# A change to a kernel

A Trainium2 kernel in raw Bass. Each change is traced through the code before it is run; then its result is given, and at the end why.

## The inputs

From the reference program:

~~~python
kernel_name = 'mk_flamingo_gated_d2_seqx_r8_1c8099'
~~~

The reference program's inputs, by name, type and shape:

~~~text
x: float32 [8, 128, 128]
ctx_1024: float32 [8, 128, 128]
mask_BxS2_bf0: bool [8, 128]
g_xattn: float32 [2]
g_ffn: float32 [2]
L0_xattn_Wq: float32 [128, 1024]
L0_xattn_Wk: float32 [128, 1024]
L0_xattn_Wv: float32 [128, 1024]
L0_xattn_Wo: float32 [1024, 128]
L0_xattn_bo: float32 [128]
L0_ffn_gate_w: float32 [12, 128]
L0_ffn_expert_bias: float32 [12]
L0_ffn_w1: float32 [8, 256, 128]
L0_ffn_w2: float32 [8, 128, 256]
L1_xattn_Wq: float32 [128, 128]
L1_xattn_bq: float32 [128]
L1_xattn_Wk: float32 [128, 128]
L1_xattn_bk: float32 [128]
L1_xattn_Wv: float32 [128, 128]
L1_xattn_bv: float32 [128]
L1_xattn_Wo: float32 [128, 128]
L1_xattn_bo: float32 [128]
L1_ffn_router_w: float32 [128, 8]
L1_ffn_router_b: float32 [8]
L1_ffn_routed_w1: float32 [8, 128, 64]
L1_ffn_routed_w3: float32 [8, 128, 64]
L1_ffn_routed_w2: float32 [8, 64, 128]
L1_ffn_shared_w1: float32 [2, 128, 64]
L1_ffn_shared_w3: float32 [2, 128, 64]
L1_ffn_shared_w2: float32 [2, 64, 128]
~~~

## The kernel

This version passes the check below. Parts that the changes do not touch are left out, as marked.

~~~python
import math
from contextlib import ExitStack
import numpy as np
import concourse.bass as bass
from concourse import mybir
F32 = mybir.dt.float32
F32R = mybir.dt.float32r
BF16 = mybir.dt.bfloat16
U8 = mybir.dt.uint8
ALU = mybir.AluOpType
ACT = mybir.ActivationFunctionType
X = mybir.AxisListType.X
P = 128
B = 8
T = B * P
HALF = T // 2
# ... lines 17 to 35 left out
def ring_order():
    uses = [("k", 0, 0), ("k", 0, 1), ("t", 0, 0), ("v", 0, 0), ("q", 0, 0), ("q", 0, 1), ("v", 0, 1)]
    for u in range(UNITS):
        s = u // 2 + 1
        if s < STEPS:
            uses += ([("k", s, 0), ("q", s, 0), ("k", s, 1)] if u % 2 == 0 else
                     [("q", s, 1), ("v", s, 0), ("v", s, 1)])
        uses += {4: [("t", 0, 1)], 12: [("t", 1, 0)], 13: [("l", 0, 0)], 14: [("k1", 0), ("k1", 1)],
                 15: [("v1", 0), ("v1", 1)]}.get(u, [])
# ... lines 45 to 56 stand in the diff
        if pair1(n) < C1 - 1:
            uses.append(("b", n))
        uses += {2: [("l", 1, 1)], 4: [("g", 1)]}.get(n, [])
# ... lines 60 to 68 stand in the diff
def build(nc, x, ctxT, mask, g_x, g_f, w0, wo0, bo0, gw0, gb0, f0w1, f0w2,
          wqk1, bqk1, wv1, bv1, wo1, bo1, gw1, gb1, f1w13, f1w2,
          ident, causal, k_rows, zeros, pairs, rev0, rev1, out):
    with ExitStack() as ctx:
        def sb(name, shape, dt=F32):
            return ctx.enter_context(nc.sbuf_tensor(name, shape, dt))
        def sem(name):
            return ctx.enter_context(nc.semaphore(name))
        x_sb = sb("x_sb", [P, B, P])
# ... lines 78 to 96 left out
        xn = sb("xn", [P, B, P])
        xnT = sb("xnT", [P, HALF])
        xnT_hi = sb("xnT_hi", [P, T], F32R)
        xnT_lo = sb("xnT_lo", [P, T], F32R)
# ... lines 101 to 110 left out
        q1s = arena_r[:, 0:4 * T].rearrange("p (i t) -> p i t", i=4)
# ... lines 112 to 134 left out
        q1_hi = sb("q1_hi", [P, HALF], F32R)
        q1_lo = sb("q1_lo", [P, HALF], F32R)
# ... lines 137 to 145 left out
        gate0 = sb("gate0", [P, B, E0])
        gate1 = sb("gate1", [P, HB, 2, 32])
        wzero = sb("wzero", [P, B])
        gateT = q1_hi
# ... lines 150 to 156 left out
        f1_r = sb("f1_r", [P, 2, 2 * C1 * P], F32R)
        f1_hi, f1_lo = f1_r[:, 0], f1_r[:, 1]
        k1_hi, k1_lo = f1_r[:, 0, 0:T], f1_r[:, 1, 0:T]
# ... lines 160 to 168 stand in the diff
            return slice(HB * h, HB * (h + 1))
        def batch(b):
            return slice(P * b, P * (b + 1))
# ... lines 172 to 175 left out
        def area(*name):
            return MB if name in SPARE else SLOT[AREA[name] % 3]
        in_x = [sem("in_x0"), sem("in_x1")]
        in_ctx = [sem("in_ctx0"), sem("in_ctx1")]
        in_id, in_mask, in_misc, in_r0, in_f0, in_f0w2, in_wo, in_w1, in_wv1, in_r1, in_f1, in_f1w2 = (
            sem(n) for n in ("in_id", "in_mask", "in_misc", "in_r0", "in_f0", "in_f0w2", "in_wo", "in_w1", "in_wv1",
                             "in_r1", "in_f1", "in_f1w2"))
        in_rows = sem("in_rows")
        in_w0 = [sem("in_w0a"), sem("in_w0b")]
        consts, ctx_hi, ctx_lo, mask_done, tanh_done, bog_done, bqk_done = (
            sem(n) for n in ("consts", "ctx_hi", "ctx_lo", "mask_done", "tanh_done", "bog_done", "bqk_done"))
        w_first = sem("w_first")
        w_hi, w_lo, f0_his, f0_los, f1_his, f1_los, w1_his, w1_los = (
            sem(n) for n in ("w_hi", "w_lo", "f0_his", "f0_los", "f1_his", "f1_los", "w1_his", "w1_los"))
        full = [sem("full0"), sem("full1")]
        logit_in = sem("logit_in")
        q_ready, k_ready, v_ready = sem("q_ready"), sem("k_ready"), sem("v_ready")
        scores, masked, maxed, shifted, turned, expd, o_full, o_sum, o_done = (
            sem(n) for n in ("scores", "masked", "maxed", "shifted", "turned", "expd", "o_full", "o_sum", "o_done"))
        stat, rstds, normed_, hi_, lo_, flat_, biased, res = (
            sem(n) for n in ("stat", "rstd", "xn", "xhi", "xlo", "xflat", "biased", "res"))
        diff, ediff, gated = ([sem(f"{n}{i}") for i in range(2)] for n in ("diff", "ediff", "gated"))
        h_full, hid_done, y_full, added = (sem(n) for n in ("h_full", "hid_done", "y_full", "added"))
        k1_his, k1_los, v1_done, v1_clear, v1_pad, k_moved = (
# ... lines 200 to 208 stand in the diff
        gate_clear = sem("gate_clear")
        gate_hi, gate_lo, pairs_done, in_pairs = sem("gate_hi"), sem("gate_lo"), sem("pairs_done"), sem("in_pairs")
        h1_full, silu1, up1, y1_full = (sem(n) for n in ("h1_full", "silu1", "up1", "y1_full"))
        fin, stored = sem("fin"), sem("stored")
        order = {e: [sem(f"{e}_order"), 0] for e in ("dve", "pool")}
        def link(eng, name, ins):
# ... lines 215 to 217 left out
            eng.wait_ge(c[0], c[1])
        def ring(name):
            return MB[:, USE[name] % 2, :]
        def wait_full(eng, name):
            eng.wait_ge(full[USE[name] % 2], USE[name] // 2 + 1)
        def ring_read(kind, a, b=0):
            return {"k": (k_ready, 2 * a + b + 1), "q": (q_ready, 2 * a + b + 1), "v": (v_ready, 2 * a + b + 1),
                    "t": (lo_, nth(a, b)), "l": (logit_in, nth(a, b)),
# ... lines 226 to 232 stand in the diff
        def wait_area(eng, *name):
            if name in SPARE:
                for r in range(2):
                    wait_full(eng, ("a", SPARE.index(name), r))
            else:
# ... lines 238 to 246 stand in the diff
            def spread(dst, src, n, s):
                sp.dma_start(dst, src.rearrange("(a t) -> a t", a=1).to_broadcast([P, n])).then_inc(s, 16)
            xt = x.rearrange("b t d -> t b d")
            sp.dma_start(x_sb[:, seqs(0), :], xt[:, seqs(0), :]).then_inc(in_x[0], 16)
            sp.dma_start(w0_raw[:, 0], w0[0]).then_inc(in_w0[0], 16)
            sp.dma_start(id_sb[:], ident).then_inc(in_id, 16)
            sp.dma_start(causal_sb[:], causal).then_inc(in_mask, 16)
            spread(mask_u8[:], mask, T, in_mask)
            sp.dma_start(x_sb[:, seqs(1), :], xt[:, seqs(1), :]).then_inc(in_x[1], 16)
            sp.dma_start(ctx_f[:, half(1)], ctxT[:, half(1)]).then_inc(in_ctx[1], 16)
            sp.dma_start(w0_raw[:, 1], w0[1]).then_inc(in_w0[1], 16)
            sp.dma_start(k_rows_sb[:], k_rows).then_inc(in_rows, 16)
# ... lines 259 to 262 left out
            for g in range(2, G):
                sp.wait_ge(*((w_first, 2) if g == 2 else (w_lo, 2)))
                sp.dma_start(w0_raw[:, g % 2], w0[g]).then_inc(in_w0[g % 2], 16)
            sp.dma_start(wo_sb[:], wo0.rearrange("c p n -> p c n")).then_inc(in_wo, 16)
            sp.dma_start(gw_sb[0][:], gw0).then_inc(in_r0, 16)
            spread(gb_sb[0][:], gb0, E0, in_r0)
            spread(rev_sb[0][:], rev0, E0, in_r0)
            sp.dma_start(ew_raw[:].rearrange("p (e n) -> p e n", e=E0F), f0w1.rearrange("e p n -> p e n")
                         ).then_inc(in_f0, 16)
            sp.dma_start(f0_w2[:].rearrange("p e c n -> p e (c n)"), f0w2.rearrange("e p n -> p e n")
                         ).then_inc(in_f0w2, 16)
            sp.dma_start(w1_raw[:], wqk1).then_inc(in_w1, 16)
            sp.dma_start(bqk_raw[:], bqk1).then_inc(in_w1, 16)
            sp.dma_start(wv1_sb[:], wv1).then_inc(in_wv1, 16)
            spread(bv1_sb[:], bv1, P, in_wv1)
            sp.dma_start(wo1_sb[:], wo1).then_inc(in_wv1, 16)
            sp.dma_start(gw_sb[1][:], gw1).then_inc(in_r1, 16)
            spread(gb_sb[1][:], gb1, E1, in_r1)
            spread(rev_sb[1][:], rev1, E1, in_r1)
            def send_heads(dram, c, src, sent):
                sp.dma_start(dram.rearrange("i (j r) t -> (i j) r t", j=4)[:, DH1 * c:DH1 * (c + 1), :], src.bitcast(F32)
                             ).then_inc(sent, 16)
            def place_heads(dst, dram, moved):
# ... lines 286 to 293 stand in the diff
            sp.wait_ge(k1_los, 2)
            for c, src in enumerate((k1_hi, k1_lo, k1_hi)):
                send_heads(k_dram, c, src, k_sent)
            sp.wait_ge(k_sent, 48)
            place_heads(k1s, k_dram, k_moved)
            sp.wait_ge(f0_los, 4)
            sp.dma_start(ew_raw[:, 0:2 * P * C1].rearrange("p (e n) -> p e n", e=C1), f1w13.rearrange("e p n -> p e n")
                         ).then_inc(in_f1, 16)
# ... lines 302 to 316 stand in the diff
                sp.dma_start(ot[:, 2 * k:2 * k + 2, :], xn[:, 2 * k:2 * k + 2, :]).then_inc(stored, 16)
            sp.wait_ge(stored, 64)
        @block.gpsimd
        def _(pool):
# ... lines 321 to 330 left out
            def split_w0(gr, part):
                sl = slice(0, 512) if part == 0 else slice(512, 768)
# ... lines 333 to 354 left out
            def normalise1(b):
                pool.wait_ge(o_sum1, 3 * (b + 1))
                g.tensor_tensor(oT1[:, batch(b)], o_sb[:, b % 2, 0:P], R1[:, b % 2], ALU.mult).then_inc(o_done1, 1)
# ... lines 358 to 363 left out
            g.memset(k1_lo.bitcast(F32), 0.0).then_inc(row_made, 1)
# ... lines 365 to 373 left out
            hooks = {0: [lambda: split_w0(2, 0), lambda: split_w0(2, 1)],
# ... lines 375 to 388 left out
            hooks = {0: [lambda: add_bias(2, 1)], 4: [lambda: split_f1(0), lambda: split_f1(1)],
# ... lines 390 to 400 left out
        def _(act):
            sc = nc.scalar
            def split_ctx(h):
                act.wait_ge(in_ctx[h], 16)
                sc.activation(ctxT_hi[:, half(h)], ctx_f[:, half(h)], ACT.Copy).then_inc(ctx_hi, 1)
            def split_w0(gr, part):
                sl = slice(0, 512) if part == 0 else slice(512, 768)
                act.wait_ge(in_w0[gr % 2], 16 * (gr // 2 + 1))
                sc.activation(w0_hi[:, gr, sl], w0_raw[:, gr % 2, sl], ACT.Copy).then_inc(w_hi, 1)
            def split_f0(piece):
                sl = slice(512 * piece, 512 * (piece + 1))
                act.wait_ge(in_f0, 16)
                sc.activation(f0_hi[:, sl], ew_raw[:, sl], ACT.Copy).then_inc(f0_his, 1)
            def split_f1(piece):
                sl = slice(320 * piece, 320 * (piece + 1))
                act.wait_ge(in_f1, 16)
                if piece == 0:
                    act.wait_ge(k_sent, 48)
                sc.activation(f1_hi[:, sl], ew_raw[:, sl], ACT.Copy).then_inc(f1_his, 1)
# ... lines 420 to 424 left out
            def xnT_hi_copy(n, h):
                name = ("t", n, h)
                wait_full(act, name)
                sc.activation(xnT_hi[:, half(h)], ring(name), ACT.Copy).then_inc(hi_, 1)
# ... lines 429 to 435 left out
            def keys0(s, p):
# ... lines 437 to 440 left out
                ins = sc.activation(kT[:, s % 2, p, :], ring(name), ACT.Copy)
                ins.then_inc(k_ready, 1)
            def values0(s, w):
# ... lines 444 to 447 left out
                ins = sc.activation(v0[:, s % 2, 2 * w:2 * w + 2, :], ring(name).rearrange("p (b n) -> p b n", b=2),
                                    ACT.Copy)
                ins.then_inc(v_ready, 1)
            def exp0(u, b):
                act.wait_ge(turned, 2 * u + b + 1)
                if u:
                    act.wait_ge(o_full, u)
                sc.activation(PT[:, b], TP[:, b, :].rearrange("p (h q) -> p h q", h=H4), ACT.Exp).then_inc(expd, 1)
            def keys1(h):
# ... lines 457 to 463 stand in the diff
                act.wait_ge(row_made, 1)
                sc.activation(k1_hi, k1_lo.bitcast(F32), ACT.Identity, bias=k_rows_sb[:, 0:1]).then_inc(row_made, 1)
            def queries1(h):
# ... lines 467 to 473 stand in the diff
                act.wait_ge(v1_clear, 16)
                heads = slice(HB * h, HB * (h + 1)), slice(None), slice(DH1 * i, DH1 * (i + 1))
                sc.activation(v1pad[:, :, i].rearrange("p b (j d) -> p b j d", j=4)[:, *heads],
                              v1f[:].rearrange("p b (j d) -> p b j d", j=4)[:, *heads], ACT.Copy).then_inc(v1_pad, 1)
            def silu0(n, c):
                act.wait_ge(h_full, 2 * n + c + 1)
                if n > 1:
# ... lines 481 to 490 stand in the diff
                    wait_full(act, ("o", b - 3))
                elif b == j == 0:
                    act.wait_ge(full[USE["y0", 1, 1] % 2], USE["y0", 1, 1] // 2 + 1)
                ins = sc.activation(PT1[b % 3][:, 2 * j:2 * j + 2], area("t", b, j)[:].rearrange("p j (i q) -> p j i q", i=4),
                                    ACT.Exp)
                ins.then_inc(expd1, 1)
            def copy_outputs(b):
                name = ("o", b)
                wait_full(act, name)
                if b > 1:
                    act.wait_ge(o_done1, b - 1)
                sc.activation(o_sb[:, b % 2], ring(name)[:, 0:2 * P], ACT.Copy).then_inc(o_copied, 1)
            def silu_1(n):
# ... lines 504 to 510 stand in the diff
                wait_full(act, name)
# ... lines 512 to 518 stand in the diff
                sc.activation(sel, sel_raw, ACT.Copy).then_inc(pairs_done, 1)
            act.dma_start(ctx_f[:, half(0)], ctxT[:, half(0)]).then_inc(in_ctx[0], 16)
            split_w0(0, 0)
# ... lines 522 to 525 left out
            xnT_hi_copy(0, 0)
# ... lines 527 to 534 left out
            sc.activation(tanh_g[:], gates_in[:], ACT.Tanh).then_inc(tanh_done, 1)
            hooks = {0: [lambda: split_w0(2, 0), lambda: split_w0(2, 1)], 2: [lambda: split_w0(3, 0), lambda: split_w0(3, 1)],
# ... lines 537 to 539 left out
                     12: [lambda: xnT_hi_copy(1, 0)], 14: [lambda: keys1(0), lambda: keys1(1)]}
            for u in range(UNITS):
# ... lines 542 to 552 left out
                        values0(s, 1)
                for hook in hooks.get(u, ()):
                    hook()
# ... lines 556 to 564 stand in the diff
                for hook in hooks.get(n, ()):
                    hook()
# ... lines 567 to 584 stand in the diff
            copy_outputs(B - 3)
            sc.activation(spare[:], tanh_g[:, 0:1], ACT.Silu)
            copy_outputs(B - 2)
            xnT_hi_copy(3, 0)
            copy_outputs(B - 1)
            hooks = {1: [lambda: gates_hi(0)], 2: [lambda: xnT_hi_copy(3, 1)], 5: [lambda: gates_hi(1)]}
            for n in range(N1):
                silu_1(n)
                for hook in hooks.get(n, ()):
                    hook()
        @block.vector
        def _(dve):
# ... lines 597 to 612 left out
            def xnT_lo_copy(n, h):
                name = ("t", n, h)
                dve.wait_ge(hi_, nth(n, h))
                if n % 2:
                    v.tensor_copy(xnT[:], ring(name)).then_inc(flat_, 1)
                ins = v.tensor_tensor(xnT_lo[:, half(h)], ring(name), xnT_hi[:, half(h)].bitcast(F32), ALU.subtract)
                ins.then_inc(lo_, 1)
# ... lines 620 to 652 left out
            def normalise(u):
# ... lines 654 to 657 left out
                v.transpose(sumT[:], OC[:, 1, 0:P].rearrange("p (c r) -> p c r", r=32)).then_inc(o_sum, 1)
# ... lines 659 to 750 left out
            def split_w1(j):
                sl = slice(P * j, P * (j + 1))
# ... lines 753 to 755 left out
            def keys1(h):
                name = ("k1", h)
                dve.wait_ge(k1_his, h + 1)
                ins = v.scalar_tensor_tensor(k1_lo[:, half(h)], ring(name), bqk[:, 1:2], k1_hi[:, half(h)].bitcast(F32),
                                             ALU.add, ALU.subtract)
                ins.then_inc(k1_los, 1)
            def queries1(h):
                name = ("q1", h)
                dve.wait_ge(q1_his, h + 1)
# ... lines 765 to 770 stand in the diff
                dve.wait_ge(in_wv1, 48)
                ins = v.tensor_tensor(v1f[:, seqs(h), :], by_seq(ring(name)),
                                      bv1_sb[:].unsqueeze(1).to_broadcast([P, HB, P]), ALU.add)
                ins.then_inc(v1_done, 1)
            def max1(b, j):
                wait_area(dve, "s", b, j)
                ins = v.tensor_reduce(NM[:].rearrange("p (j r) -> p j r", r=32)[:, 2 * j:2 * j + 2, 24:28],
                                      area("s", b, j)[:].rearrange("p j (i k) -> p j i k", i=4), X, ALU.max, negate=True)
                ins.then_inc(maxed1, 1)
            def shift1(b):
                name = ("m", b)
                wait_full(dve, name)
                wait_queries(dve, b)
                v.tensor_tensor(q1s[:, :, batch(b)], q1s[:, :, batch(b)].bitcast(F32),
                                ring(name)[:, 0:P].unsqueeze(1).to_broadcast([P, 4, P]), ALU.add).then_inc(shifted1, 1)
            def normalise1(b):
                dve.wait_ge(o_copied, b + 1)
                v.transpose(sumT[:], o_sb[:, b % 2, P:2 * P].rearrange("p (c r) -> p c r", r=32)).then_inc(o_sum1, 1)
                dve.wait_ge(o_sum1, 3 * b + 1)
                v.reciprocal(rsum1[:], sumT[:, :, 0:4]).then_inc(o_sum1, 1)
                dve.wait_ge(o_sum1, 3 * b + 2)
                if b > 1:
                    dve.wait_ge(o_done1, b - 1)
                v.transpose(R1[:, b % 2].rearrange("p (c i d) -> p c i d", c=4, i=4),
                            rsum1[:].unsqueeze(3).to_broadcast([P, 4, 4, DH1])).then_inc(o_sum1, 1)
                if b == B - 1:
                    dve.wait_ge(o_sum1, 3 * (b + 1))
                    dve.wait_ge(o_done1, b)
                    v.tensor_tensor(oT1[:, batch(b)], o_sb[:, b % 2, 0:P], R1[:, b % 2], ALU.mult).then_inc(o_done1, 1)
            def hidden1(n):
                h, c = n // C1, pair1(n)
# ... lines 802 to 808 stand in the diff
                else:
                    ins.then_inc(up1, 1)
                    wait_full(dve, ("b", n))
                    dve.wait_ge(up1, 2 * n + 1)
                    v.tensor_tensor(hid[:, n % 2, 1, :], hid[:, n % 2, 1, :], ring(("b", n)), ALU.mult).then_inc(up1, 1)
            def gates_lo(h):
                dve.wait_ge(gate_hi, h + 1)
                v.tensor_tensor(gateT[32:64, :], ring(("g", h))[32:64, :], gateT[32:64, :].bitcast(F32), ALU.subtract
                                ).then_inc(gate_lo, 1)
# ... lines 818 to 824 stand in the diff
            split_ctx(0)
            normed(0, 0)
            split_w0(1)
            xnT_lo_copy(0, 0)
            make_mask(0)
            hooks = {1: [lambda: split_ctx(1)], 2: [lambda: statistics(0, 1), output_bias], 3: [lambda: normed(0, 1)],
                     4: [lambda: xnT_lo_copy(0, 1)], 5: [lambda: make_mask(1)],
                     10: [lambda: stats_after(1, 0), bias_qk],
                     11: [lambda: split_w1(0), lambda: split_w1(1), lambda: normed(1, 0)],
                     12: [lambda: xnT_lo_copy(1, 0)], 13: [lambda: route_best(0, 0, (0,))],
                     14: [lambda: route_best(0, 0, (1,)), lambda: keys1(0), lambda: keys1(1)],
                     15: [lambda: values1(0), lambda: values1(1), lambda: route_gates(0, 0)]}
            for u in range(UNITS):
# ... lines 838 to 845 left out
                for hook in hooks.get(u, ()):
                    hook()
            normalise(UNITS - 1)
            hooks = {0: [lambda: residual(0, 1, 0)], 1: [lambda: residual(0, 1, 1), lambda: stats_after(1, 1)],
# ... lines 850 to 875 stand in the diff
                    max1(b + 1, 1)
                for hook in mid.get(b, ()):
                    hook()
                normalise1(b - 2)
                for hook in late.get(b, ()):
                    hook()
            normalise1(B - 2)
            xnT_lo_copy(3, 0)
            normalise1(B - 1)
# ... lines 885 to 887 left out
            hooks = {0: [lambda: route_gates(1, 0), lambda: stats_after(3, 1), lambda: gates_lo(0), lambda: normed(3, 1)], 1: [lambda: xnT_lo_copy(3, 1)],
                     2: [lambda: route_best(1, 1)], 3: [lambda: route_gates(1, 1)], 4: [lambda: gates_lo(1)],
                     5: [lambda: finish(0, 0), lambda: finish(0, 1)]}
            for n in range(N1):
                hidden1(n)
                for hook in hooks.get(n, ()):
# ... lines 894 to 897 left out
        def _(pe):
            mm = nc.tensor.matmul
            taken = [0]
            def take(name):
# ... lines 902 to 908 stand in the diff
                ins.then_inc(full[USE[name] % 2], 1)
            def three(out_, w, m, start=True, stop=True):
                mm(out_, w[0], m[0], start=True, stop=False)
                mm(out_, w[0], m[1], start=False, stop=False)
                return mm(out_, w[1], m[0], start=False, stop=True)
            def keep_clock(dst, times):
# ... lines 915 to 923 stand in the diff
                pe.wait_ge(normed_, HB * nth(n, h))
                if n == h == 0:
                    pe.wait_ge(in_id, 16)
                for b in range(HB):
                    ins = nc.tensor.transpose(bank[:, batch(b)], xn[:, HB * h + b, :], id_sb[:])
                done(name, ins)
# ... lines 930 to 934 left out
            def keys0(s, p):
                h, g = s // G, s % G
                name = ("k", s, p)
                bank = take(name)
# ... lines 939 to 1010 left out
            def logits(n, h):
                name = ("l", n, h)
                bank = take(name)
                ne = E0 if n == 0 else E1
                pe.wait_ge(flat_, nth(n, h))
                pe.wait_ge((in_r0, in_r1)[n], 48)
                for b in range(HB):
                    ins = mm(bank[:, ne * b:ne * (b + 1)], xnT[:, batch(b)], gw_sb[n][:], start=True, stop=True)
                done(name, ins)
# ... lines 1020 to 1048 left out
            def keys1(h):
                name = ("k1", h)
                bank = take(name)
                pe.wait_ge(w1_los, 2)
                done(name, three(bank, (w1_hi[:, P:2 * P], w1_lo[:, P:2 * P]), (ctxT_hi[:, half(h)], ctxT_lo[:, half(h)])))
            def values1(h):
                name = ("v1", h)
                bank = take(name)
                pe.wait_ge(in_wv1, 48)
                for b in range(HB):
                    ins = mm(bank[:, batch(b)], ctx_f[:, batch(HB * h + b)], wv1_sb[:], start=True, stop=True)
                done(name, ins)
            def queries1(h):
                name = ("q1", h)
# ... lines 1063 to 1073 stand in the diff
            def area_for(*name):
                if name in SPARE:
                    for r in range(2):
                        take(("a", SPARE.index(name), r))
                elif AREA[name] > 2:
                    pe.wait_ge(*area_read(*AREAS[AREA[name] - 3]))
                elif AREA[name] == 2:
                    pe.wait_ge(added, N0)
                else:
                    pe.wait_ge(hid_done, 2 * (N0 - 1 + AREA[name]))
                return area(*name)
            def area_done(name, last):
                if name in SPARE:
                    for r in range(2):
                        last[r].then_inc(full[r], 1)
                else:
                    last[1].then_inc(slot_full[AREA[name] % 3], 1)
            def scores1(b, j):
                name = ("s", b, j)
                bank = area_for(*name)
                pe.wait_ge(k_moved, 16)
                wait_queries(pe, b)
                last = [None, None]
                for i in range(4):
                    for r in range(2):
                        rows = slice(32 * (2 * j + r), 32 * (2 * j + r + 1))
                        last[r] = mm(bank[:, r, batch(i)], q1s[rows, i, batch(b)], k1s[rows, i, batch(b)],
                                     start=True, stop=True)
                area_done(name, last)
# ... lines 1103 to 1110 stand in the diff
                    for r in range(2):
                        rows = slice(32 * (2 * j + r), 32 * (2 * j + r + 1))
                        last[r] = mm(bank[:, r, batch(i)], k1s[rows, i, batch(b)], q1s[rows, i, batch(b)],
                                     start=True, stop=True)
                area_done(name, last)
            def maxima1(b):
                name = ("m", b)
                bank = take(name)
                pe.wait_ge(maxed1, 2 * (b + 1))
                done(name, nc.tensor.transpose(bank[:, 0:P], NM[:], id_sb[:]))
            def values_of(b):
                bank = take(("o", b))
                pe.wait_ge(expd1, 2 * (b + 1))
                pe.wait_ge(v1_pad, 4 * (b // HB + 1))
                for i in range(4):
                    for j in range(4):
                        rows = slice(32 * j, 32 * (j + 1))
                        mm(bank[rows, 0:P], v1pad[:, b, i, rows], PT1[b % 3][:, j, i, :], start=(i == 0), stop=(i == 3))
            def sums_of(b):
                name = ("o", b)
                for i in range(4):
                    for j in range(4):
                        rows = slice(32 * j, 32 * (j + 1))
                        ins = mm(ring(name)[rows, P:2 * P], row_of[:, i, :], PT1[b % 3][:, j, i, :],
                                 start=(i == 0), stop=(i == 3))
                done(name, ins)
            def outputs1(b):
                values_of(b)
                sums_of(b)
            def output1(h, w):
# ... lines 1141 to 1143 left out
                for b in range(2):
                    ins = mm(bank[:, batch(b)], oT1[:, batch(HB * h + 2 * w + b)], wo1_sb[:], start=True, stop=True)
                done(name, ins)
            def hidden1(n):
                h, c = n // C1, pair1(n)
                if n == 0:
                    pe.wait_ge(f1_los, 4)
                    pe.wait_ge(lo_, nth(3, 0))
                    pe.wait_ge(*area_read("t", B - 2, 1))
                elif n == 1:
                    pe.wait_ge(*area_read("t", B - 1, 0))
                elif n > 1:
                    pe.wait_ge(up1, 2 * (n - 1))
                    if n == C1:
# ... lines 1158 to 1164 stand in the diff
                first, last = n % C1 == 0, n % C1 == C1 - 1
                pe.wait_ge(up1, 2 * (n + 1))
                if n == 0:
# ... lines 1168 to 1174 stand in the diff
                name = ("g", h)
                bank = take(name)
                if h == 0:
                    keep_clock(bank[:, 256:512], 10)
                pe.wait_ge(gated[1], h + 1)
                for b in range(HB):
                    ins = nc.tensor.transpose(bank[0:64, batch(b)], gate1[:, b].rearrange("p g e -> p (g e)"), id_sb[:])
                done(name, ins)
            def spread_gates(n):
                name = ("b", n)
                bank = take(name)
# ... lines 1186 to 1188 left out
                done(name, mm(bank, pair_sel[:, c, :], gateT[:], start=True, stop=True))
# ... lines 1190 to 1198 left out
            hooks = {4: [lambda: xn_transposes(0, 1)], 12: [lambda: xn_transposes(1, 0)], 13: [lambda: logits(0, 0)],
                     14: [lambda: keys1(0), lambda: keys1(1)], 15: [lambda: values1(0), lambda: values1(1)]}
            pe.wait_ge(consts, 8)
            for u in range(UNITS + 1):
# ... lines 1203 to 1219 left out
                for hook in hooks.get(u, ()):
# ... lines 1221 to 1224 left out
                    turn0(u, 1)
                if u in (8, 9):
                    output0(0, u - 8)
# ... lines 1228 to 1236 stand in the diff
                if n + 1 < N0:
                    hidden0(n + 1)
# ... lines 1239 to 1266 stand in the diff
                    output1(0, 1)
                    turned1(b, 0)
# ... lines 1269 to 1279 stand in the diff
                turned1(b, 0)
                turned1(b, 1)
            outputs1(B - 2)
            xn_transposes(3, 0)
            outputs1(B - 1)
            logits(1, 0)
# ... lines 1286 to 1293 left out
            xn_transposes(3, 1)
# ... lines 1295 to 1351 left out
~~~

## The check

Each version is built for the chip and then run in the instruction-level simulator with its race detector on. The run must end, and the outputs must be finite and agree with the reference within bounds. A version can fail by a data race, a semaphore race, a deadlock, NaN or inf, wrong values, a read of memory that it has not written, or a refusal by the build. The simulator fills memory that was never written with NaN and refuses most reads of bytes that still belong to an earlier tile.

## Change 1, to the kernel above

~~~diff
--- before.py
+++ after.py
@@ -45,12 +45,13 @@
         uses += {8: [("y0", 0, 0)], 9: [("y0", 0, 1)]}.get(u, [])
     for n in range(N0):
         uses += {0: [("y0", 1, 0)], 1: [("y0", 1, 1)], 4: [("t", 1, 1)], 5: [("l", 0, 1)], 10: [("t", 2, 0), ("q1", 0)],
-                 13: [("a", 0, 0), ("a", 0, 1)], 14: [("a", 1, 0), ("a", 1, 1)], 15: [("m", 0)]}.get(n, [])
-    uses += [("a", 2, 0), ("a", 2, 1), ("w", 0), ("t", 2, 1), ("m", 1), ("q1", 1), ("o", 0), ("m", 2)]
-    uses += [("p", i) for i in range(4)]
-    for b in range(3, B):
-        uses += ([("m", 7), ("y1", 0, 0), ("y1", 0, 1), ("o", 5)] if b == 7 else
-                 [("m", 3), ("o", 1)] if b == 3 else [("o", b - 2), ("m", b)])
+                 11: [("p", 0, 0), ("p", 0, 1)], 12: [("p", 0, 2), ("p", 0, 3), ("a", 0, 0), ("a", 0, 1)],
+                 13: [("a", 1, 0), ("a", 1, 1), ("m", 0)],
+                 14: [("a", 2, 0), ("a", 2, 1), ("a", 3, 0), ("a", 3, 1)], 15: [("m", 1)]}.get(n, [])
+    uses += [("o", 0), ("t", 2, 1), ("o", 1), ("m", 2), ("q1", 1)]
+    uses += [("p", 1, i) for i in range(4)] + [("m", 3)]
+    for b in range(4, B):
+        uses += [("m", 7), ("y1", 0, 0), ("y1", 0, 1), ("o", 5)] if b == 7 else [("o", b - 2), ("m", b)]
     uses += [("o", B - 2), ("t", 3, 0), ("o", B - 1), ("l", 1, 0)]
     uses += [("y1", 1, 0), ("y1", 1, 1), ("g", 0), ("b", 1), ("t", 3, 1)]
     for n in range(2, N1):
@@ -60,9 +61,9 @@
     return uses
 RING = ring_order()
 USE = {name: k for k, name in enumerate(RING)}
-SPARE = [("s", 0, 0), ("s", 0, 1), ("t", 0, 0)]
-AREAS = [("s", 1, 0), ("s", 1, 1), ("t", 0, 1)]
-for seq in range(1, B):
+SPARE = [("s", 0, 0), ("s", 0, 1), ("s", 1, 0), ("s", 1, 1)]
+AREAS = [("t", 0, 0), ("t", 0, 1), ("s", 2, 0), ("t", 1, 0), ("t", 1, 1), ("s", 2, 1)]
+for seq in range(2, B):
     AREAS += [("s", seq + 1, 0), ("s", seq + 1, 1)] if seq + 1 < B else []
     AREAS += [("t", seq, 0), ("t", seq, 1)]
 AREA = {name: k for k, name in enumerate(AREAS)}
@@ -160,9 +161,9 @@
         f1_w2 = sb("f1_w2", [P, C1, P])
         hid = sb("hid", [P, 2, 2, HALF])
         k_dram = nc.dram_tensor("k_dram", (4, P, T), F32, kind="Internal").ap()
-        q_dram = nc.dram_tensor("q_dram", (4, P, HALF), F32, kind="Internal").ap()
         SP, TP, OC, MB = (ctx.enter_context(nc.psum_tensor(n, [P, 2, 512], F32)) for n in ("SP", "TP", "OC", "MB"))
         SLOT = [SP, TP, OC]
+        HID1, SUM1 = [SLOT[AREA["t", b, j] % 3] for b, j in ((B - 2, 1), (B - 1, 0))], SLOT[AREA["t", B - 1, 1] % 3]
         def half(h):
             return slice(HALF * h, HALF * (h + 1))
         def seqs(h):
@@ -200,9 +201,8 @@
             sem(n) for n in ("k1_his", "k1_los", "v1_done", "v1_clear", "v1_pad", "k_moved"))
         warm_set = sem("warm_set")
         row_made, row_sent = sem("row_made"), sem("row_sent")
-        k_sent, q_sent = sem("k_sent"), sem("q_sent")
-        q1_his, q1_los, placed = sem("q1_his"), sem("q1_los"), sem("placed")
-        q_moved = [sem(f"q_moved{i}") for i in range(2)]
+        k_sent = sem("k_sent")
+        q1_his, q1_los, placed, placed_too = sem("q1_his"), sem("q1_los"), sem("placed"), sem("placed_too")
         slot_full = [sem(f"slot_full{i}") for i in range(3)]
         maxed1, shifted1, expd1, o_copied, o_sum1, o_done1 = (
             sem(n) for n in ("maxed1", "shifted1", "expd1", "o_copied", "o_sum1", "o_done1"))
@@ -226,7 +226,7 @@
                     "y0": (res, 2 * a + b + 1), "y1": (res, 4 + 2 * a + b + 1),
                     "k1": (k1_los, a + 1), "v1": (v1_done, a + 1), "q1": (q1_los, a + 1),
                     "m": (shifted1, a + 1), "o": (o_copied, a + 1), "g": (gate_lo, a + 1),
-                    "p": (placed, a + 1), "a": ((maxed1, 1), (maxed1, 2), (expd1, 1))[a if kind == "a" else 0],
+                    "p": (placed, b + 3) if a else ((placed, placed_too)[b % 2], b // 2 + 1), "a": (maxed1, a + 1),
                     "b": (up1, 2 * a + 2)}[kind]
         def area_read(kind, b, j):
             return (maxed1 if kind == "s" else expd1), 2 * b + j + 1
@@ -238,9 +238,10 @@
                 eng.wait_ge(slot_full[AREA[name] % 3], AREA[name] // 3 + 1)
         def wait_queries(eng, b):
             if b < HB:
-                eng.wait_ge(q_moved[b // 2], 16)
+                eng.wait_ge(placed, 2)
+                eng.wait_ge(placed_too, 2)
             else:
-                eng.wait_ge(placed, 4)
+                eng.wait_ge(placed, 6)
         block = ctx.enter_context(nc.Block())
         @block.sync
         def _(sp):
@@ -286,8 +287,7 @@
                 sp.dma_start(dst.bitcast(F32), dram.rearrange("i p t -> p i t")).then_inc(moved, 16)
             sp.wait_ge(row_made, 2)
             send_heads(k_dram, 3, k1_hi, row_sent)
-            send_heads(q_dram, 3, k1_lo[:, 0:HALF], row_sent)
-            sp.wait_ge(row_sent, 32)
+            sp.wait_ge(row_sent, 16)
             wait_full(sp, ("v", STEPS - 1, 1))
             sp.wait_ge(scores, UNITS)
             spread(v1pad.rearrange("p b i n -> p (b i n)"), zeros, 4 * T, v1_clear)
@@ -302,15 +302,6 @@
             sp.wait_ge(v1_done, 2)
             sp.dma_start(sel_raw, pairs).then_inc(in_pairs, 16)
             sp.dma_start(f1_w2[:], f1w2.rearrange("e p n -> p e n")).then_inc(in_f1w2, 16)
-            sp.wait_ge(q1_his, 1)
-            send_heads(q_dram, 0, q1_hi[:], q_sent)
-            send_heads(q_dram, 1, q1_hi[:], q_sent)
-            sp.wait_ge(q1_los, 1)
-            send_heads(q_dram, 2, q1_lo[:], q_sent)
-            sp.wait_ge(q_sent, 48)
-            for w in range(2):
-                tok = slice(2 * P * w, 2 * P * (w + 1))
-                place_heads(q1s[:, :, tok], q_dram[:, :, tok], q_moved[w])
             ot = out.rearrange("b t d -> t b d")
             for k in range(4):
                 sp.wait_ge(fin, k + 1)
@@ -457,7 +448,7 @@
                 name = ("k1", h)
                 wait_full(act, name)
                 act.wait_ge(bqk_done, 1)
-                act.wait_ge(row_sent, 32)
+                act.wait_ge(row_sent, 16)
                 sc.activation(k1_hi[:, half(h)], ring(name), ACT.Identity, bias=bqk[:, 1:2]).then_inc(k1_his, 1)
             def key_rows():
                 act.wait_ge(in_rows, 16)
@@ -467,7 +458,7 @@
                 name = ("q1", h)
                 wait_full(act, name)
                 if h:
-                    act.wait_ge(q_sent, 48)
+                    wait_full(act, ("p", 0, 3))
                 sc.activation(q1_hi[:], ring(name), ACT.Identity, bias=bqk[:, 0:1]).then_inc(q1_his, 1)
             def values1(h, i):
                 act.wait_ge(v1_done, h + 1)
@@ -481,10 +472,10 @@
                     act.wait_ge(y_full, n - 1)
                 bank = (SP, TP)[n % 2]
                 sc.activation(hid[:, n % 2, c, :], bank[:, c, :], ACT.Silu).then_inc(hid_done, 1)
-            def place_queries(i):
-                name = ("p", i)
+            def place_queries(h, i):
+                name = ("p", h, i)
                 wait_full(act, name)
-                sc.activation(q1s[:, i, half(1)], ring(name), ACT.Copy).then_inc(placed, 1)
+                sc.activation(q1s[:, i, half(h)], ring(name), ACT.Copy).then_inc(placed, 1)
             def exp1(b, j):
                 wait_area(act, "t", b, j)
                 if b > 2:
@@ -504,7 +495,7 @@
                 act.wait_ge(h1_full, n + 1)
                 if n > 1:
                     act.wait_ge(up1, 2 * (n - 1))
-                bank = (OC, SP)[n % 2]
+                bank = HID1[n % 2]
                 sc.activation(hid[:, n % 2, 0, :], bank[:, 0, :], ACT.Silu).then_inc(silu1, 1)
             def gates_hi(h):
                 name = ("g", h)
@@ -512,7 +503,7 @@
                 if h:
                     act.wait_ge(up1, 2 * C1)
                 else:
-                    act.wait_ge(placed, 4)
+                    act.wait_ge(placed, 6)
                 sc.activation(gateT[0:64, :], ring(name)[0:64, :], ACT.Copy).then_inc(gate_hi, 1)
             def select_rows():
                 act.wait_ge(in_pairs, 16)
@@ -556,9 +547,10 @@
                 if s >= STEPS:
                     exp0(u, 0)
                 exp0(u, 1)
-            hooks = {4: [lambda: xnT_hi_copy(1, 1)],
+            hooks = {4: [lambda: xnT_hi_copy(1, 1)], 5: [select_rows],
                      6: [lambda: values1(0, 0), lambda: values1(0, 1)], 7: [lambda: values1(0, 2), lambda: values1(0, 3)],
-                     8: [lambda: values1(1, 0), lambda: values1(1, 1)], 9: [lambda: values1(1, 2), lambda: values1(1, 3)], 10: [lambda: xnT_hi_copy(2, 0)], 11: [lambda: queries1(0)], 12: [select_rows]}
+                     8: [lambda: values1(1, 0), lambda: values1(1, 1)], 9: [lambda: values1(1, 2), lambda: values1(1, 3)], 10: [lambda: xnT_hi_copy(2, 0)], 11: [lambda: queries1(0)],
+                     12: [lambda: place_queries(0, 0), lambda: place_queries(0, 2)]}
             for n in range(N0):
                 silu0(n, 0)
                 silu0(n, 1)
@@ -567,18 +559,21 @@
             sc.activation(spare[:], tanh_g[:, 0:1], ACT.Exp)
             exp1(0, 0)
             exp1(0, 1)
-            xnT_hi_copy(2, 1)
-            queries1(1)
-            copy_outputs(0)
             exp1(1, 0)
             exp1(1, 1)
+            copy_outputs(0)
+            xnT_hi_copy(2, 1)
+            copy_outputs(1)
+            queries1(1)
+            exp1(2, 0)
             for i in range(4):
-                place_queries(i)
+                place_queries(1, i)
+            exp1(2, 1)
             hooks = {4: [lambda: split_f1(0), lambda: split_f1(1)], 5: [lambda: split_f1(2), lambda: split_f1(3)]}
-            for b in range(2, B):
+            for b in range(3, B):
                 for hook in hooks.get(b, ()):
                     hook()
-                if 2 < b < B - 1:
+                if 3 < b < B - 1:
                     copy_outputs(b - 2)
                 exp1(b, 0)
                 exp1(b, 1)
@@ -765,6 +760,10 @@
                 ins = v.scalar_tensor_tensor(q1_lo[:], ring(name), bqk[:, 0:1], q1_hi[:].bitcast(F32),
                                              ALU.add, ALU.subtract)
                 ins.then_inc(q1_los, 1)
+            def place_queries(i):
+                name = ("p", 0, i)
+                wait_full(dve, name)
+                v.tensor_copy(q1s[:, i, half(0)], ring(name)).then_inc(placed_too, 1)
             def values1(h):
                 name = ("v1", h)
                 wait_full(dve, name)
@@ -802,7 +801,7 @@
                 dve.wait_ge(silu1, n + 1)
                 if n > 1:
                     dve.wait_ge(y1_full, n - 1)
-                bank = (OC, SP)[n % 2]
+                bank = HID1[n % 2]
                 ins = v.tensor_tensor(hid[:, n % 2, 1, :], hid[:, n % 2, 0, :], bank[:, 1, :], ALU.mult)
                 if c == C1 - 1:
                     ins.then_inc(up1, 2)
@@ -818,7 +817,7 @@
             def finish(h, w):
                 b = HB * h + 2 * w
                 dve.wait_ge(y1_full, C1 * (h + 1))
-                v.scalar_tensor_tensor(xn[:, b:b + 2, :], TP[:, h, 2 * P * w:2 * P * (w + 1)].rearrange("p (b d) -> p b d", b=2),
+                v.scalar_tensor_tensor(xn[:, b:b + 2, :], SUM1[:, h, 2 * P * w:2 * P * (w + 1)].rearrange("p (b d) -> p b d", b=2),
                                        tanh_g[:, 3:4], x_sb[:, b:b + 2, :], ALU.mult, ALU.add).then_inc(fin, 1)
             statistics(0, 0)
             split_w0(0)
@@ -850,26 +849,28 @@
                      2: [lambda: normed(1, 1)], 3: [lambda: xnT_lo_copy(1, 1)],
                      4: [lambda: route_best(0, 1, (0,))], 5: [lambda: route_best(0, 1, (1,))],
                      6: [lambda: route_gates(0, 1)], 7: [lambda: stats_of_sum(0)], 8: [lambda: normed(2, 0)],
-                     9: [lambda: xnT_lo_copy(2, 0), lambda: queries1(0)], 12: [lambda: max1(0, 0)],
-                     13: [lambda: max1(0, 1)], 14: [lambda: shift1(0)]}
+                     9: [lambda: xnT_lo_copy(2, 0), lambda: queries1(0)], 10: [lambda: place_queries(1)],
+                     11: [lambda: place_queries(3), lambda: max1(0, 0), lambda: max1(0, 1)],
+                     12: [lambda: shift1(0), lambda: max1(1, 0)], 13: [lambda: max1(1, 1)], 14: [lambda: shift1(1)]}
             dve.wait_ge(consts, 6)
             for n in range(N0):
                 expert0(n)
                 for hook in hooks.get(n, ()):
                     hook()
             stats_of_sum(1)
-            max1(1, 0)
+            max1(2, 0)
             normed(2, 1)
-            max1(1, 1)
+            max1(2, 1)
             xnT_lo_copy(2, 1)
-            shift1(1)
-            max1(2, 0)
+            normalise1(0)
+            shift1(2)
+            max1(3, 0)
             queries1(1)
-            max1(2, 1)
+            max1(3, 1)
             mid = {7: [lambda: residual(1, 0, 0), lambda: residual(1, 0, 1),
                                                        lambda: stats_after(3, 0)]}
             late = {7: [lambda: normed(3, 0)]}
-            for b in range(2, B):
+            for b in range(3, B):
                 shift1(b)
                 if b + 1 < B:
                     max1(b + 1, 0)
@@ -902,7 +903,7 @@
                 k = USE[name]
                 assert taken[0] == k, (name, k, taken[0])
                 taken[0] += 1
-                if k > 1 and RING[k - 2][0] != "w":
+                if k > 1:
                     pe.wait_ge(*ring_read(*RING[k - 2]))
                 return MB[:, k % 2, :]
             def done(name, ins):
@@ -915,9 +916,6 @@
                 for _ in range(times):
                     ins = mm(dst, warm_sb[:, 0:P], warm_sb[:, 0:dst.shape[-1]], start=True, stop=True)
                 return ins
-            def fill_wait(b):
-                name = ("w", b)
-                done(name, keep_clock(take(name)[:, 0:256], 16))
             def xn_transposes(n, h):
                 name = ("t", n, h)
                 bank = take(name)
@@ -1063,11 +1061,11 @@
                 bank = take(name)
                 pe.wait_ge(lo_, nth(2, h))
                 done(name, three(bank, (w1_hi[:, 0:P], w1_lo[:, 0:P]), (xnT_hi[:, half(h)], xnT_lo[:, half(h)])))
-            def spread_queries(i):
-                name = ("p", i)
+            def spread_queries(h, i):
+                name = ("p", h, i)
                 bank = take(name)
                 pe.wait_ge(pairs_done, 1)
-                pe.wait_ge(q1_los, 2)
+                pe.wait_ge(q1_los, h + 1)
                 rows = slice(32 * i, 32 * (i + 1))
                 mm(bank, head_sel[rows, 0], q1_hi[rows, :], start=True, stop=False)
                 done(name, mm(bank, head_sel[rows, 1], q1_lo[rows, :], start=False, stop=True))
@@ -1103,8 +1101,6 @@
             def turned1(b, j):
                 name = ("t", b, j)
                 bank = area_for(*name)
-                if b == j == 0:
-                    keep_clock(bank[:, 0, 0:256], 8)
                 pe.wait_ge(shifted1, b + 1)
                 last = [None, None]
                 for i in range(4):
@@ -1158,7 +1154,7 @@
                         pe.wait_ge(lo_, nth(3, 1))
                 for k in range(2):
                     o = slice(2 * P * c + P * k, 2 * P * c + P * (k + 1))
-                    ins = three((OC, SP)[n % 2][:, k, :], (f1_hi[:, o], f1_lo[:, o]), (xnT_hi[:, half(h)], xnT_lo[:, half(h)]))
+                    ins = three(HID1[n % 2][:, k, :], (f1_hi[:, o], f1_lo[:, o]), (xnT_hi[:, half(h)], xnT_lo[:, half(h)]))
                 ins.then_inc(h1_full, 1)
             def expert1(n):
                 h, c = n // C1, pair1(n)
@@ -1168,7 +1164,7 @@
                     pe.wait_ge(in_f1w2, 16)
                     pe.wait_ge(*area_read("t", B - 1, 1))
                 for t in range(HB):
-                    ins = mm(TP[:, h, batch(t)], hid[:, n % 2, 1, batch(t)], f1_w2[:, c, :],
+                    ins = mm(SUM1[:, h, batch(t)], hid[:, n % 2, 1, batch(t)], f1_w2[:, c, :],
                              start=(first and t == 0), stop=last, skip_group_check=True)
                 ins.then_inc(y1_full, 1)
             def gates_turn(h):
@@ -1228,9 +1224,12 @@
                 if u == UNITS - 1:
                     hidden0(0)
             hooks = {0: [lambda: output0(1, 0)], 1: [lambda: output0(1, 1)], 4: [lambda: xn_transposes(1, 1)],
-                     5: [lambda: logits(0, 1)], 10: [lambda: xn_transposes(2, 0)], 14: [lambda: scores1(0, 1)],
-                     15: [lambda: maxima1(0), lambda: scores1(1, 0)]}
-            mid = {10: [lambda: queries1(0)], 13: [lambda: scores1(0, 0)]}
+                     5: [lambda: logits(0, 1)], 10: [lambda: xn_transposes(2, 0)],
+                     12: [lambda: spread_queries(0, 2), lambda: spread_queries(0, 3)], 13: [lambda: scores1(0, 1)],
+                     14: [lambda: scores1(1, 0)],
+                     15: [lambda: turned1(0, 0), lambda: turned1(0, 1), lambda: maxima1(1)]}
+            mid = {10: [lambda: queries1(0)], 11: [lambda: spread_queries(0, 0), lambda: spread_queries(0, 1)],
+                   12: [lambda: scores1(0, 0)], 13: [lambda: maxima1(0)], 14: [lambda: scores1(1, 1)]}
             for n in range(N0):
                 for hook in hooks.get(n, ()):
                     hook()
@@ -1239,28 +1238,28 @@
                 for hook in mid.get(n, ()):
                     hook()
                 expert0(n)
-            scores1(1, 1)
-            turned1(0, 0)
-            turned1(0, 1)
-            fill_wait(0)
-            xn_transposes(2, 1)
-            maxima1(1)
-            scores1(2, 0)
-            scores1(2, 1)
-            queries1(1)
-            outputs1(0)
             turned1(1, 0)
             turned1(1, 1)
-            maxima1(2)
+            values_of(0)
+            scores1(2, 0)
+            sums_of(0)
             scores1(3, 0)
             scores1(3, 1)
-            spread_queries(0)
-            spread_queries(1)
+            scores1(2, 1)
+            xn_transposes(2, 1)
+            outputs1(1)
+            maxima1(2)
+            queries1(1)
             turned1(2, 0)
-            spread_queries(2)
             turned1(2, 1)
-            spread_queries(3)
-            for b in range(3, B):
+            for i in range(4):
+                spread_queries(1, i)
+            maxima1(3)
+            scores1(4, 0)
+            scores1(4, 1)
+            turned1(3, 0)
+            turned1(3, 1)
+            for b in range(4, B):
                 if b == B - 1:
                     maxima1(b)
                     output1(0, 0)
@@ -1269,11 +1268,8 @@
                     turned1(b, 1)
                     outputs1(b - 2)
                     break
-                if b == 3:
-                    maxima1(b)
                 values_of(b - 2)
-                if b > 3:
-                    maxima1(b)
+                maxima1(b)
                 scores1(b + 1, 0)
                 scores1(b + 1, 1)
                 sums_of(b - 2)
~~~

### Trace

1. Hunks in diff order.
- `ring_order`: "p" becomes ("p", h, i); "a" grows to four pairs; "w" goes; tail reordered.
- `SPARE`/`AREAS`: s00, s01, s10, s11 go to MB; the areas are renumbered over SP, TP, OC.
- `q_dram` goes; `HID1`, `SUM1` are computed from `AREA`.
- Semaphores: `q_sent`, `q_moved` go, `placed_too` comes; `ring_read` and `wait_queries` follow.
- SP: the q row send and the query round trip go; `row_sent` counts 16.
- ACT: `row_sent` 16, `queries1(1)` waits for p03, `place_queries(h, i)`, `HID1`, `placed` 6, `select_rows` moves from hook 12 to 5, tail reordered.
- DVE: `place_queries`, `HID1`, `SUM1`, earlier max/shift/normalise.
- PE: no "w" exception, `spread_queries(h, i)`, no clock filler, banks, new issue order.

2. Does the PE take in ring order, as `assert taken[0] == k` demands? n=10: t20, q10. n=11 mid: p00, p01. n=12: hooks p02, p03, mid a0 pair. n=13: a1 pair, then m0. n=14: a2, a3. n=15: two areas, then m1. Tail: `values_of(0)` o0, t21, o1, m2, q11, p10..p13, m3; b=4 gives o2, m4; b=7 gives m7, y1, y1, o5. It equals the list.

3. The pair a2 follows the single m0, so one of a0 and a2 starts on an odd bank, while scores write `bank[:, r]` by r. Is a bank overwritten or mis-signalled? Both takes happen before any matmul, a2's waits being for a11 (`maxed1` 2) and m0 (`shifted1` 1), so both banks are free. Each bank receives one increment of its `full`, and `wait_area` waits for both. Parity does not matter.

4. Ring counts. ACT places p00, p02, making `placed` 1, 2; DVE places p01, p03, making `placed_too` 1, 2; then p10..p13 make `placed` 3..6. `ring_read` gives b//2+1 and b+3, which agree. "a" gives `maxed1` a+1; the DVE order s00, s01, s10, s11 gives 1..4. `wait_queries` needs 2 and 2 for b<4, then 6.

5. Areas by hand: t00=0, t01=1, s20=2, t10=3, t11=4, s21=5, s30=6, s31=7, t20=8, t21=9, s40=10, s41=11, t30=12 ... t60=24, t61=25, t70=26, t71=27. PE order per slot: SP t00, t10, s30, t21; TP t01, t11, s31, s40; OC s20, s21, t20, s41. Issuing s30 before s21 crosses slots only, so `slot_full` stays in order. First uses: SP waits `hid_done` 30, which covers even n=14; TP waits 32, which covers n=15; OC waits `added` 16. Last uses are TP t61, OC t70, SP t71. `HID1` is therefore (TP, OC) and `SUM1` is SP, guarded by `area_read("t", B - 2, 1)`, then ("t", B-1, 0), then ("t", B-1, 1). All three match.

6. Deadlock in the loop? DVE hook 9 waits for ACT's `queries1(0)`, after `silu0(11)`; that needs hidden0(11), issued at PE n=10 before `queries1(0)`, and `y_full` 10. These do not depend on DVE hook 10. p00/p01 at PE mid 11 need `q1_los` 1 and `pairs_done`. p02 waits for ACT hook 12, whose silu0(12) uses hidden0(12), issued before mid 11. p03 waits for DVE hook 10, after expert0(10), which the PE has issued. a01 waits for `place_queries(3)` in DVE hook 11, after PE expert0(11). `max1(0,1)` needs PE hook 13; the PE reaches it with DVE's expert0(11) already added. `shift1(0)` waits for m0 at mid 13; `max1(1,0)` for a2 at hook 14. The PE's a30 needs `maxed1` 3, just produced; m1 needs 4 from DVE hook 13. `turned1(0,1)` at 15 needs silu0(15), whose h_full comes from n=14 and whose `y_full` 14 is met. The exact slot wait inside `expert0` is left out, but DVE has always finished expert n-1 or n-2 before waiting. No cycle shows.

7. Tail. t10 and t11 wait `expd1` 1, 2. o0 waits a31, `maxed1` 4, and `expd1` 2. s30, s31 wait `expd1` 3, 4. s21 waits `maxed1` 5, from `max1(2, 0)`. t21 of the ring waits m1's read, `shifted1` 2. o1 waits `o_copied` 1; ACT does this before `xnT_hi_copy(2, 1)`. m2 waits DVE's `xnT_lo_copy(2, 1)` and `maxed1` 6. q11 waits `o_copied` 2. `turned1(2,0)` waits `shifted1` 3, after `normalise1(0)`, which needs only `o_copied` 1. `turned1(2,1)` waits `maxed1` 7. p10 waits `q1_los` 2; ACT's `queries1(1)` precedes `exp1(2, 0)`. p12 waits `placed` 3, behind `exp1(2,0)`, whose area is already issued. m3 waits `placed` 5 and `maxed1` 8. s40 waits 8, s41 `expd1` 5, t30 `expd1` 6, t31 `maxed1` 9. At b=4, s51 waits `expd1` 7, with exp1(3,0) requiring only o0. It closes, and b=5, 6 repeat it.

8. Do the loops cover everything? `normalise1`: 0, then 1..5, 6, 7. `copy_outputs`: 0, 1, then 2..4, then 5, 6, 7. `exp1` 2 is explicit, 3..7 loop. NM is overwritten by max1(b+1) only after `shift1(b)` waited for m(b), in hooks 12, 14 and the tail alike.

9. Are `q1_hi`/`q1_lo` overwritten too early now that `q_sent` is gone? ACT waits for full of p03; matmuls complete in program order per the Trainium skill's tensor-engine page, so all four spreads are finished, and they waited `q1_los` 1, covering DVE's read. DVE rewrites `q1_lo` after `q1_his` 2. `gateT` aliases `q1_hi`, and `placed` 6 follows the last spread.

10. Is every row of the q1s first half written? Each spread starts a [128, 512] group and the copy covers all partitions, for i=0..3 across ACT and DVE. The zero row that `q_dram` row 3 supplied must come from `head_sel`, as the second half already takes it. `tensor_copy` PSUM to SBUF is legal on VectorE. Shifting waits for both semaphores, so the other engine's writes are ordered. These writes fall after `q1_los` 1, the point the removed DMA also waited for.

11. `row_sent` 16: one DMA remains, and k1_lo is no longer read by a q send; DVE's k1_lo rewrite follows `k1_his`, which follows `row_sent` and the ACT read. Any further wait on `row_sent` in unprinted lines cannot be seen.

12. `select_rows` at hook 5 writes `sel` seven iterations sooner. What else occupies `sel` is left out. Its input waits `in_pairs`, sent after `v1_done` 2, thus after keys1 and values1 on the PE. No printed reader conflicts.

13. PSUM collisions: row tiles r=0, 1 go to separate banks; consecutive spreads use alternate ring banks, reused only after their read. `finish(0)` reads SP bank 0 while the PE accumulates in bank 1. In o0, `scores1(2, 0)` falls between values and sums but in OC; the sums' start comes after the values' stop.

14. Weighing: ring, slots, counts and order all close. The riskiest new access is the split write of q1s by ACT and DVE, closed by `eng.wait_ge(placed, 2)` with `eng.wait_ge(placed_too, 2)`; the residue is the unseen home of `sel`. The forecast is a pass.

Verdict before the run: it passes the check (chance of passing: 83 in 100).

### Result

The version passed the check. It also gave the right result on a Trainium2 chip.

## Why change 1 passed

A near version deadlocked:

~~~text
DeadlockException: Deadlock detected!
simulate(): machine quiescent with 18 timeline(s) still parked — deadlock:
  core 0 I-101: parked on SemWait { wait: SyncWait { sync_type: semaphore, id: 200, ant_name: Some("fin"), wait_mode: sem_ge_imm, wait_value: Some(1), wait_reg: None }, receive_overhead_ns: 0 }
  core 0 I-1567: parked on SemWait { wait: SyncWait { sync_type: semaphore, id: 136, ant_name: Some("full1"), wait_mode: sem_ge_imm, wait_value: Some(41), wait_reg: None }, receive_overhead_ns: 11 }
[cut]
~~~

From that version to this one:

~~~diff
--- before.py
+++ after.py
@@ -49,5 +49,5 @@
                  13: [("a", 1, 0), ("a", 1, 1), ("m", 0)],
                  14: [("a", 2, 0), ("a", 2, 1), ("a", 3, 0), ("a", 3, 1)], 15: [("m", 1)]}.get(n, [])
-    uses += [("o", 0), ("o", 1), ("t", 2, 1), ("m", 2), ("q1", 1)]
+    uses += [("o", 0), ("t", 2, 1), ("o", 1), ("m", 2), ("q1", 1)]
     uses += [("p", 1, i) for i in range(4)] + [("m", 3)]
     for b in range(4, B):
@@ -863,9 +863,9 @@
             max1(2, 1)
             xnT_lo_copy(2, 1)
+            normalise1(0)
             shift1(2)
             max1(3, 0)
             queries1(1)
             max1(3, 1)
-            normalise1(0)
             mid = {7: [lambda: residual(1, 0, 0), lambda: residual(1, 0, 1),
                                                        lambda: stats_after(3, 0)]}
@@ -1244,11 +1244,10 @@
             scores1(2, 0)
             sums_of(0)
-            values_of(1)
+            scores1(3, 0)
+            scores1(3, 1)
             scores1(2, 1)
             xn_transposes(2, 1)
-            scores1(3, 0)
-            scores1(3, 1)
+            outputs1(1)
             maxima1(2)
-            sums_of(1)
             queries1(1)
             turned1(2, 0)
~~~

The place most easily broken is the tail of the two-bank `MB` ring. `take` makes the PE wait `ring_read(*RING[k - 2])` before it reuses a bank. The rule from the code is that the use two places back must be finished by instructions the PE has already issued.

In the near version the ring ran `("o", 0), ("o", 1), ("t", 2, 1), ("m", 2)`, so m2 waited for the read of o1, `o_copied` 2. The PE queue issued `values_of(1)`, then `maxima1(2)`, and only then `sums_of(1)`, whose `done` signals o1. ACT's `copy_outputs(1)` could not start, so the PE waited on an increment that stood behind itself.

The message fits. With 16 units and 8 steps (inferred, not printed), m2 is ring use 81, bank 1, count 41. `full1` at 41 is then likely DVE's `wait_full` in `shift1(2)`. SP's wait on `fin` is downstream.

Here the ring runs o0, t21, o1, m2, and `outputs1(1)` finishes o1 before `maxima1(2)`. m2 now waits `lo_` from `xnT_lo_copy(2, 1)`, and o1 waits `o_copied` 1. ACT orders `copy_outputs(0)`, `xnT_hi_copy(2, 1)`, `copy_outputs(1)`, `queries1(1)` to match.

The trace in hindsight. The forecast was right. Step 7 decided it: "o1 waits `o_copied` 1", "m2 waits DVE's `xnT_lo_copy(2, 1)`" and "q11 waits `o_copied` 2" all recount correctly, and the wait of m2 is the one that the near version got wrong: there it was `o_copied` 2. Step 14 ranked the split write of q1s as riskiest, while the near run broke in the ring tail that step 7 had closed.

Step 6 left the slot waits in `expert0` open, step 10 inferred the zero row from `head_sel`, step 11 left unseen `row_sent` waits and step 12 the home of `sel`. The simulator pass settles these for this version in the simulator; the correct chip run is separate evidence.

To carry over. When PE work is reordered around a two-bank ring whose `take` waits on the use two places back, check that this use's `done` is issued earlier on the PE, especially where one use is split into parts such as `values_of` and `sums_of`.
